# A change to a kernel

A Trainium2 kernel in raw Bass. Each change is traced through the code before it is run; then its result is given, and at the end why.

## The inputs

From the reference program:

~~~python
kernel_name = 'mk_cond_seq_d4_seqx_r4_331e31'
~~~

The reference program's inputs, by name, type and shape:

~~~text
x: float32 [16, 256, 256]
cond_1024: float32 [16, 256]
mask_BxS_bk0: bool [16, 256]
L0_cond_W_mod: float32 [256, 1536]
L0_cond_b_mod: float32 [1536]
L0_cond_W_qkv: float32 [256, 3072]
L0_cond_W_out: float32 [1024, 256]
L0_cond_b_out: float32 [256]
L0_cond_W1: float32 [256, 1024]
L0_cond_b1: float32 [1024]
L0_cond_W2: float32 [1024, 256]
L0_cond_b2: float32 [256]
L1_cond_norm1_w: float32 [256]
L1_cond_film1_w: float32 [256, 512]
L1_cond_film1_b: float32 [512]
L1_cond_q_w: float32 [256, 256]
L1_cond_q_b: float32 [256]
L1_cond_k_w: float32 [256, 256]
L1_cond_k_b: float32 [256]
L1_cond_v_w: float32 [256, 256]
L1_cond_v_b: float32 [256]
L1_cond_proj_w: float32 [256, 256]
L1_cond_proj_b: float32 [256]
L1_cond_norm2_w: float32 [256]
L1_cond_film2_w: float32 [256, 512]
L1_cond_film2_b: float32 [512]
L1_cond_mlp_w1: float32 [256, 1024]
L1_cond_mlp_b1: float32 [1024]
L1_cond_mlp_w2: float32 [1024, 256]
L1_cond_mlp_b2: float32 [256]
L2_cond_qkv_w: float32 [256, 768]
L2_cond_proj_w: float32 [256, 256]
L2_cond_proj_b: float32 [256]
L2_cond_fc1_w: float32 [256, 1024]
L2_cond_fc1_b: float32 [1024]
L2_cond_fc2_w: float32 [1024, 256]
L2_cond_fc2_b: float32 [256]
L2_cond_ada1_w: float32 [256, 256]
L2_cond_ada1_b: float32 [256]
L2_cond_ada2_w: float32 [256, 1536]
L2_cond_ada2_b: float32 [1536]
L3_cond_W_ada: float32 [256, 256]
L3_cond_b_ada: float32 [256]
L3_cond_ln1_g: float32 [256]
L3_cond_ln1_b: float32 [256]
L3_cond_Wqkv: float32 [3072, 256]
L3_cond_qn_g: float32 [64]
L3_cond_qn_b: float32 [64]
L3_cond_kn_g: float32 [64]
L3_cond_kn_b: float32 [64]
L3_cond_Wout: float32 [256, 1024]
L3_cond_mlp_g: float32 [256]
L3_cond_mlp_b: float32 [256]
L3_cond_Wgate: float32 [8, 256]
L3_cond_fc1s: float32 [8, 1024, 256]
L3_cond_b1s: float32 [8, 1024]
L3_cond_fc2s: float32 [8, 256, 1024]
L3_cond_b2s: float32 [8, 256]
~~~

## The kernel

This version passes the check below. Parts that the changes do not touch are left out, as marked.

~~~python
import math
from contextlib import ExitStack, contextmanager
import numpy as np
import concourse.bass as bass
from concourse import mybir
F32 = mybir.dt.float32
F32R = mybir.dt.float32r
U8 = mybir.dt.uint8
U32 = mybir.dt.uint32
I32 = mybir.dt.int32
ALU = mybir.AluOpType
ACT = mybir.ActivationFunctionType
# ... lines 13 to 232 left out
class Attention:
    def __init__(self, name, heads, d, scale, gated, norm, eps):
# ... lines 235 to 249 left out
        self.qknorm = name == "L3a"
        turns = [("qk", c) for c in range(self.chunks)] + [("v", n) for n in range(self.vpieces)]
        if self.qknorm:
            turns += [("norm", 0), ("norm", 1)]
        self.ln_step = min(6, self.units)
        for step in range(self.units + 1):
            if step == self.ln_step:
                turns.append(("ln", 0))
            if self.qknorm and step + 2 < self.units:
                turns.append(("norm", step + 2))
        if len(turns) % 2:
            turns.append(("spare", 0))
        self.turns = turns
# ... lines 263 to 266 left out
class Residual:
    def __init__(self, nc, dve, nm, n, s, bufs, g, eps):
        self.nc, self.dve, self.nm, self.n, self.s, self.bufs, self.g, self.eps = nc, dve, nm, n, s, bufs, g, eps
    def take(self, i, outs, gate, ready):
        nc, dve, s, (y, y2, stats, mv, ve, rstd, y_bias) = self.nc, self.dve, self.s, self.bufs
        dve.wait_ge(*ready)
        if self.nm[:2] in ("L0", "L2"):
            for t0, k, view in outs:
# ... lines 275 to 279 left out
                ins.then_inc(s["taken"], 1)
            dve.wait_ge(s["taken"], len(outs) * (i + 1))
            return
        dve.wait_ge(s["xh"], i + 1) if self.nm[:2] == "L1" else None
        for t0, k, view in outs:
            tile = self.g["x"][:, bass.ds(i * self.n + t0, k), :]
            nc.vector.tensor_tensor(tile, view, tile, ALU.add).then_inc(s["taken"], 1)
        dve.wait_ge(s["taken"], len(outs) * (i + 1))
# ... lines 288 to 316 left out
def attention(nc, t, g, a):
    qknorm, masked = a.qknorm, a.name == "L2a"
    nm, C, U, HN, OC = a.name, a.chunks, a.units, a.hn, a.oc
    NR = len(a.turns)
    AT = {turn: n for n, turn in enumerate(a.turns)}
# ... lines 322 to 324 left out
    COPY = a.turns[1] if C == 8 else a.turns[0]
    FOLD, HIGH, LOW = a.turns[3:6] if C == 8 else a.turns[1:4]
    OVER = {a.turns[6 + n]: [n] for n in range(a.pieces)} if C == 8 else {}
# ... lines 328 to 331 left out
    with semaphores(nc, nm) as sem, ExitStack() as ctx:
        sb = lambda n, s, d=F32: ctx.enter_context(nc.sbuf_tensor(f"{nm}_{n}", s, d))
        pb = lambda n: ctx.enter_context(nc.psum_tensor(f"{nm}_{n}", [P, 512], F32))
# ... lines 335 to 337 left out
        o_ps, sum_ps = pb("o"), pb("sum")
# ... lines 339 to 392 left out
        xm_done, xhi_done, xlo_done = sem("xm"), sem("xhi"), sem("xlo")
# ... lines 394 to 398 left out
        st_done, p_done, pv_done = sem("st"), sem("p"), sem("pv")
        rsum_done, rsum_hi_done, rsum_lo_done = sem("rsum"), sem("rsum_hi"), sem("rsum_lo")
        o_done, on_done, ohi_done, olo_done = sem("o_raw"), sem("on"), sem("ohi"), sem("olo")
        klo_done, sums_done, fold_done, over_done = sem("klo"), sem("sums"), sem("fold"), sem("over")
        out_done, taken = sem("out"), sem("taken")
        gate_in, ep_done, xh_done, ep_step = sem("gate_in"), sem("ep"), sem("xh"), sem("ep_step")
        passed = sem("passed")
        raw_done, sq_done, var_done, ln_done, rq_done = (sem(x) for x in ("raw", "sq", "var", "lnv", "rq"))
# ... lines 407 to 426 left out
        def _(sp):
# ... lines 428 to 436 left out
            elif nm == "L1a":
# ... lines 438 to 446 left out
        def _(pool):
# ... lines 448 to 457 left out
            def tail(j):
                if a.gated or nm == "L1a":
                    gated_wait(gate_in, (32 * j + 32 + (16 if nm == "L2a" else 0)) if a.gated else 16)
                    gated_wait(xn_done, j + 1)
                    tiles, row = g["x"][:, bass.ds(j * TT, TT), :], gate[:, 1 if a.gated else 0, :]
                    nc.gpsimd.tensor_tensor(tiles, tiles, row.unsqueeze(1).to_broadcast([P, TT, D]), ALU.add).then_inc(xh_done, 1)
                if nm == "L2a":
                    gated_wait(ve2_done, j + 1)
                    nc.gpsimd.tensor_tensor(rstd2[:], ve2[:], g["mhalf"][:, 0:TT], ALU.pow).then_inc(rstd2_done, 1)
# ... lines 467 to 485 left out
            else:
                next_tokens(0)
                with pool.Fori(1, B - 1) as i:
                    if a.one:
                        next_tokens(i)
                    tail(i - 1)
                    if not a.one:
                        next_tokens(i)
                tail(B - 2)
                tail(B - 1)
        @block.scalar
        def _(act):
# ... lines 498 to 512 left out
            def body(i, first, final):
                for kind, c in a.turns:
# ... lines 515 to 519 left out
                    if kind != "qk":
                        continue
                    bank = bank_of("qk", c)
                    act.wait_ge(turn_done, i * NR + AT["qk", c] + 1)
                    if qknorm:
# ... lines 525 to 527 left out
                        nc.scalar.activation(sq[:], bank[:], ACT.Square).then_inc(sq_done, 1)
                    elif nm == "L1a":
# ... lines 530 to 557 left out
                def exp(u):
                    for kt in range(TT):
# ... lines 560 to 563 left out
                        nc.scalar.activation(prob[:, u % 2, kt, 0:HN * N], st_ps[kt][:, 0:HN * N], ACT.Exp,
                                             scale=a.scale, bias=bias).then_inc(p_done, 1)
# ... lines 566 to 570 left out
                def outputs(u):
                    rows = o_rows(a, u)
                    act.wait_ge(pv_done, i * U + u + 1)
                    if a.one:
                        nc.scalar.activation(o_raw[:].rearrange("p c n -> p (c n)"), o_ps[:], ACT.Copy).then_inc(o_done, 1)
                    else:
                        nc.scalar.activation(o_raw[rows, u // a.upc, :], o_ps[rows, 0:N], ACT.Copy).then_inc(o_done, 1)
# ... lines 578 to 581 left out
                for step in range(U + 3):
# ... lines 583 to 590 left out
                    if step == LN_STEP and not final:
# ... lines 592 to 604 left out
        def _(pe):
# ... lines 606 to 620 left out
            def variances(i, c):
                pe.wait_ge(sq_done, i * C + c + 1)
# ... lines 623 to 627 left out
            def fold_sums(j):
                pe.wait_ge(sums_done, j + 1)
                mm(sum_ps[0:16, N:2 * N], g["fold"][:], sums[:], start=True, stop=True).then_inc(fold_done, 1)
# ... lines 631 to 641 left out
            def project(j, tiles=range(TT)):
                pe.wait_ge(olo_done, (j + 1) * a.pieces)
                for tt in tiles:
                    for c in range(OC):
                        last = three(o_ps[:, tt * D:(tt + 1) * D],
# ... lines 647 to 649 left out
            def body(i, first, final):
# ... lines 651 to 653 left out
                pe.wait_ge(xlo_done, i + 1)
                for kind, c in a.turns:
# ... lines 656 to 660 left out
                    if kind == "qk":
# ... lines 662 to 670 left out
                    elif kind == "v":
# ... lines 672 to 713 left out
                def scores_t(u):
# ... lines 715 to 717 left out
                    for kt in range(TT):
                        if u >= 1:
                            pe.wait_ge(p_done, 2 * (i * U + u) - 1 + kt)
# ... lines 721 to 733 left out
                def weighted(u):
                    if u or not first:
                        pe.wait_ge(o_done, i * U + u)
                    if u == 0 and not first:
                        pe.wait_ge(rsum_done, i)
                        pe.wait_ge(taken, i)
                    def products(kt, h):
                        hd = HN * u + h
                        ps = prob[:, u % 2, kt, h * N:(h + 1) * N]
                        if a.one:
                            for c in range(C):
                                mm(o_ps[:, c * N:(c + 1) * N], v[:, kt, c * P:(c + 1) * P], ps,
                                   start=(kt == 0 and c == 0), stop=(kt == TT - 1), skip_group_check=True)
                        else:
                            at = o_row(a, u, h)
                            mm(o_ps[at:at + a.vd, 0:N], v[:, kt, hd * a.vd:(hd + 1) * a.vd], ps,
                               start=(kt == 0), stop=(kt == TT - 1), skip_group_check=True)
                    def sum_rows(kt, h):
# ... lines 752 to 754 left out
                        return mm(sum_ps[32 * group:32 * group + wide, 0:N], g["head_sel"][:, 31 - u:31 - u + wide],
                                  prob[:, u % 2, kt, h * N:(h + 1) * N], start=opens, stop=(u == U - 1), skip_group_check=True)
                    for kt in range(TT):
                        pe.wait_ge(p_done, 2 * (i * U + u) + kt + 1)
# ... lines 759 to 775 left out
                for step in range(U + 2):
# ... lines 777 to 780 left out
                    if step == LN_STEP and final:
                        unused(AT["ln", 0])
                    elif step == LN_STEP:
# ... lines 784 to 803 left out
        def _(dve):
# ... lines 805 to 845 left out
            def x_lo(j):
                dve.wait_ge(xhi_done, j + 1)
                V.tensor_tensor(xt[1][:], xm[:], xt[0][:].bitcast(F32), ALU.subtract).then_inc(xlo_done, 1)
# ... lines 849 to 862 left out
            def copy_sums(j):
                dve.wait_ge(pv_done, j * U + U)
                V.tensor_copy(sums[:], sum_ps[:, 0:N]).then_inc(sums_done, 1)
            def sums_over(j):
                dve.wait_ge(fold_done, j + 1)
                V.reciprocal(rsum[:], sum_ps[0:a.heads, N:2 * N]).then_inc(rsum_done, 1)
# ... lines 869 to 889 left out
            res = Residual(nc, dve, nm, TT, {"step": ep_step, "taken": taken, "done": ep_done, "xh": xh_done, "ve2": ve2_done,
# ... lines 891 to 894 left out
            def take_projection(j):
                dve.wait_ge(out_done, TT * (j + 1))
                dve.wait_ge(olo_done, (j + 1) * a.pieces)
                res.take(j, [(0, TT, o_ps[:].rearrange("p (t d) -> p t d", d=D))], lambda t0, k: the_gate(k),
# ... lines 899 to 902 left out
            def body(i, first, final):
# ... lines 904 to 916 left out
                for n, (kind, c) in enumerate(a.turns):
                    if a.one and not final and n == 0:
                        moments(i + 1)
                    if a.one and not final and (kind, c) == ("v", 0):
# ... lines 921 to 933 left out
                    if kind == "qk" and qknorm:
                        dve.wait_ge(sq_done, i * C + c + 1)
                        dve.wait_ge(raw_done, i * C + c + 1)
                        dve.sem_inc(turn_free, 1)
                    elif kind == "qk":
# ... lines 939 to 947 left out
                    elif kind == "v":
# ... lines 949 to 1006 left out
                for step in range(U + 2):
                    if step < U:
                        maxes(step)
                    if step == LN_STEP and not final:
# ... lines 1011 to 1014 left out
                    elif step == LN_STEP:
# ... lines 1016 to 1028 left out
                    if final:
# ... lines 1030 to 1035 left out
                        x_lo(i + 1)
                if ("spare", 0) in AT:
                    unused(NR - 1)
            body(0, True, False)
            with dve.Fori(1, B - 1) as i:
                body(i, False, False)
            body(B - 1, False, True)
            copy_sums(B - 1)
            sums_over(B - 1)
            tail_rows(B - 1)
            for n in range(a.pieces):
                over(B - 1, n)
                o_low(B - 1, n)
            take_projection(B - 1)
            finish(B - 1)
def heads64(nc, t, g, nm):
    qknorm, gated = nm == "L3a", nm == "L0a"
    U, VP, PAIRS, EPS = 8, 4, 4, 1e-5
    cols = g["cols"]
    col = lambda n: cols[:, COL_AT[n]:COL_AT[n] + 1]
    with semaphores(nc, nm) as sem, ExitStack() as ctx:
        sb = lambda n, s, d=F32: ctx.enter_context(nc.sbuf_tensor(f"{nm}_{n}", s, d))
        pb = lambda n: ctx.enter_context(nc.psum_tensor(f"{nm}_{n}", [P, 512], F32))
        st_ps = [[pb(f"st{j}{h}") for h in range(2)] for j in range(2)]
# ... lines 1060 to 1066 stand in the diff
        wo = [sb(f"wo{j}", [P, U, D], F32R) for j in range(2)]
        spread = sb("spread", [P, U * P], F32R)
        sum_sel, neg64 = sb("sum_sel", [P, PAIRS, 32]), sb("neg64", [P, 64])
        xt = [sb(f"xt{j}", [P, KD, N], F32R) for j in range(2)]
        stats, mv, ve, rstd = sb("stats", [P, TT, 6]), sb("mv", [P, TT, 2]), sb("ve", [P, TT]), sb("rstd", [P, TT])
        qk_hi, qk_lo = sb("qk_hi", [P, U, 512], F32R), sb("qk_lo", [P, U, 512], F32R)
        v = sb("v", [P, TT, 1024])
        mx, shift = sb("mx", [P, 2, 2, TT]), sb("shift", [P, 4, 2, TT, 64], F32R)
        prob = sb("prob", [P, 4, 2, 512])
        rsum = sb("rsum", [P, N])
        rsum_hi, rsum_both = sb("rsum_hi", [P, N], F32R), sb("rsum_both", [P, N], F32R)
        low_row, sign = sb("low_row", [P, 1]), sb("sign", [P, 1])
        o_hi, o_lo, o32 = sb("o_hi", [P, 2, 512], F32R), sb("o_lo", [P, 2, 512], F32R), sb("o32", [P, 2, 512])
        xm, xn = prob[:, 2, 0, :].rearrange("p (k n) -> p k n", n=N), prob[:, 2, 1, :].rearrange("p (t d) -> p t d", d=D)
        if qknorm:
            raw = sb("raw", [P, U, 512])
            o_raw = raw[:, PAIRS:U, :]
            sq = prob[:, 0:2, :, :].rearrange("p s h n -> p (s h) n")
            lnv, rstdq = prob[:, 3, 0, :], prob[:, 3, 1, :]
            rq = [sb("rq", [P, 512], F32R)[:], shift[:, 2:4, :, :, :].rearrange("p s h t q -> p (s h t q)")]
            spread_q = sb("spread_q", [P, U * P], F32R)
            means, eps_col = sb("means", [P, 8, 8]), sb("eps_col", [P, 1])
        else:
            o_raw = sb("o_raw", [P, PAIRS, 512])[:]
# ... lines 1091 to 1097 left out
        ln_done, xm_done, xhi_done, xlo_done = sem("ln"), sem("xm"), sem("xhi"), sem("xlo")
        qk_done, qkhi_done, qklo_done, vps_done, v_done = (sem(x) for x in ("qk", "qkhi", "qklo", "vps", "v"))
        s_done, mx_done, shift_done, half_done, st_done, p_done = (sem(x) for x in ("s", "mx", "shift", "half", "st", "p"))
        pv_done, sums_done, o_done = sem("pv"), sem("sums"), sem("o")
        rsum_done, rsum_hi_done, both_done, halves_done = sem("rsum"), sem("rsum_hi"), sem("both"), sem("halves")
        over_done, on_done, ohi_done, olo_done = sem("over"), sem("on"), sem("ohi"), sem("olo")
        out_done, taken, gate_in, xh_done, ep_done = (sem(x) for x in ("out", "taken", "gate_in", "xh", "ep"))
        passed, passed_dve = sem("passed"), sem("passed_dve")
        if qknorm:
            summed, centred, consts = sem("summed"), sem("centred"), sem("consts")
            raw_done, sq_done, var_done, lnv_done, rstdq_done, rqhi_done, rqlo_done = (
# ... lines 1109 to 1158 left out
        def _(pool):
# ... lines 1160 to 1165 left out
            def tail(j):
                gated_wait(gate_in, 32 * j + 32)
                gated_wait(xn_done, j + 1)
                tiles, row = g["x"][:, bass.ds(j * TT, TT), :], gate[:, 1, :]
                nc.gpsimd.tensor_tensor(tiles, tiles, row.unsqueeze(1).to_broadcast([P, TT, D]), ALU.add).then_inc(xh_done, 1)
# ... lines 1171 to 1190 left out
                gated_wait(pv_done, PAIRS * i + p + 1)
                both = prob[:, 2 * p % 4:2 * p % 4 + 2, :, :]
                nc.gpsimd.tensor_tensor(both[:, :, :, 0:N], both[:, :, :, 0:N], both[:, :, :, N:2 * N], ALU.add).then_inc(halves_done, 1)
            if qknorm:
                gated_wait(made, 2 + 2 * PAIRS)
                def shift_of(i, u):
                    gated_wait(mx_done, 2 * (U * i + u) + 2)
                    nc.gpsimd.tensor_tensor(shift[:, u % 4, :, :, :], neg64[:].unsqueeze(1).unsqueeze(1).to_broadcast([P, 2, TT, 64]),
                                            mx[:, u % 2, :, :].unsqueeze(3).to_broadcast([P, 2, TT, 64]), ALU.mult).then_inc(shift_done, 1)
                def body(i):
                    for u in range(6):
                        shift_of(i, u)
                    halves(i, 0)
                    shift_of(i, 6)
                    shift_of(i, 7)
                    halves(i, 1)
                    halves(i, 2)
                token_rstd(1)
                body(0)
                output_weights()
                with pool.Fori(1, B - 1) as i:
                    token_rstd(i + 1)
                    body(i)
# ... lines 1214 to 1222 stand in the diff
                with pool.Fori(1, B - 1) as i:
                    token_rstd(i + 1)
                    body(i)
                body(B - 1)
        @block.scalar
        def _(act):
            A = nc.scalar.activation
            def x_hi(i):
                act.wait_ge(xm_done, i + 1)
                A(xt[0][:], xm, ACT.Copy).then_inc(xhi_done, 1)
            def row_high(j):
                act.wait_ge(rsum_done, j + 1)
                A(rsum_hi[:], rsum[:], ACT.Identity, scale=sign[:]).then_inc(rsum_hi_done, 1)
            def o_high(j, n):
                act.wait_ge(on_done, PAIRS * j + n + 1)
                if n >= 2:
                    act.wait_ge(out_done, PAIRS * j + n - 1)
                A(o_hi[:, n % 2, :], o32[:, n % 2, :], ACT.Copy).then_inc(ohi_done, 1)
            def body(i, first, final):
                def qk_high(c):
                    act.wait_ge(qk_done, U * i + c + 1)
                    A(qk_hi[:, c, :], qk_bank(c)[:], ACT.Copy).then_inc(qkhi_done, 1)
                def raw_copy(c):
                    act.wait_ge(qk_done, U * i + c + 1)
                    if c >= PAIRS and not first:
                        act.wait_ge(on_done, PAIRS * (i - 1) + c - PAIRS + 1)
                    A(raw[:, c, 0:N], qk_bank(c)[:, 0:N], ACT.Identity, scale=col("qn_g2"))
                    A(raw[:, c, N:2 * N], qk_bank(c)[:, N:2 * N], ACT.Identity, scale=col("kn_g2")).then_inc(raw_done, 1)
                    if c >= 4:
                        act.wait_ge(var_done, (U // 2) * i + (c - 4) // 2 + 1)
                    A(sq[:, c % 4, :], qk_bank(c)[:], ACT.Square).then_inc(sq_done, 1)
                def norm_rows(half):
                    act.wait_ge(var_done, (U // 2) * i + 2 * half + 2)
                    if half:
                        act.wait_ge(rqlo_done, 2 * i + 1)
                    elif first:
                        act.wait_ge(wv_done, 2)
                    A(lnv, sum_ps[:], ACT.Ln, bias=eps_col[:], scale=1.0 / 64).then_inc(lnv_done, 1)
                    act.wait_ge(lnv_done, 2 * i + half + 1)
                    A(rstdq, lnv, ACT.Exp, scale=-0.5).then_inc(rstdq_done, 1)
                    act.wait_ge(rstdq_done, 2 * i + half + 1)
                    A(rq[half], rstdq, ACT.Copy).then_inc(rqhi_done, 1)
                def qn_high(u):
                    act.wait_ge(qn_done, U * i + u + 1)
                    A(qk_hi[:, u, 0:N], raw[:, u, 0:N], ACT.Identity, bias=col("qn_b2"))
                    A(qk_hi[:, u, N:2 * N], raw[:, u, N:2 * N], ACT.Identity, bias=col("kn_b2")).then_inc(qkhi_done, 1)
                def v_copy(n):
                    tt, c0 = n % 2, 512 * (n // 2)
                    act.wait_ge(vps_done, VP * i + n + 1)
                    A(v[:, tt, c0:c0 + 512], v_bank(n)[:], ACT.Copy).then_inc(v_done, 1)
                def exp(u, h):
                    act.wait_ge(st_done, 2 * (U * i + u) + h + 1)
                    A(prob[:, u % 4, h, :], st_ps[u % 2][h][:], ACT.Exp, scale=64 ** -0.5).then_inc(p_done, 1)
                def output(p):
                    act.wait_ge(pv_done, PAIRS * i + p + 1)
                    if qknorm:
                        act.wait_ge(qklo_done, U * i + PAIRS + p + 1)
                    A(o_raw[:, p, :], o_ps[:], ACT.Copy).then_inc(o_done, 1)
                for c in range(U):
                    if c == 1 and not first:
                        row_high(i - 1)
                    if qknorm and c >= 3 and c < 7 and not first:
                        o_high(i - 1, c - 3)
                    if not qknorm and c >= 4 and not first:
                        o_high(i - 1, c - 4)
                    if qknorm:
                        raw_copy(c)
                        if c == 4:
                            norm_rows(0)
                        if c >= 6:
                            qn_high(c - 6)
                    else:
                        qk_high(c)
                if qknorm:
                    v_copy(0)
                    norm_rows(1)
                    qn_high(2)
# ... lines 1300 to 1305 stand in the diff
                for p in range(PAIRS + 1):
                    if p == 1 and not final:
                        act.wait_ge(xlo_done, i + 2)
                    if p < PAIRS:
                        exp(2 * p, 0)
                        exp(2 * p, 1)
                        exp(2 * p + 1, 0)
# ... lines 1313 to 1323 stand in the diff
                            qn_high(6)
                            qn_high(7)
            if qknorm:
                nc.scalar.preload_act_table_set("natural_log_exp_and_others")
            x_hi(0)
            act.wait_ge(rows_made, 2)
            for n, (_, src, hi, _) in enumerate(pieces):
                if qknorm:
                    act.wait_ge(centred, n + 1)
                else:
                    act.wait_ge(landed[n], 16)
                A(hi, src, ACT.Copy).then_inc(hi_done, 1)
            for k in range(KD):
                act.wait_ge(v_landed[k], 16)
                A(wv[0][:, k, :], v_stage[k], ACT.Copy).then_inc(wv_hi, 1)
            act.wait_ge(spread_in, SPREADS)
            ins = A(spread[:], spread32, ACT.Copy)
            if qknorm:
                ins = A(spread_q[:], spread_q32, ACT.Copy)
                act.wait_ge(consts, 1)
            ins.then_inc(spread_done, 1)
            act.wait_ge(spread_done, 1)
            body(0, True, False)
            with act.Fori(1, B - 1) as i:
# ... lines 1348 to 1353 left out
        def _(pe):
# ... lines 1355 to 1359 left out
            def transposes(j):
                pe.wait_ge(xn_done, j + 1)
                for k in range(KD):
                    for tt in range(TT):
                        last = nc.tensor.transpose(sum_ps[:, k * N + tt * P:k * N + (tt + 1) * P],
                                                   xn[:, tt, k * P:(k + 1) * P], g["ident"][:])
                last.then_inc(ln_done, 1)
            def over(j, n):
                bank = s_ps[n % 2]
                if n == 0:
                    pe.wait_ge(both_done, j + 1)
                if n >= 2:
                    pe.wait_ge(on_done, PAIRS * j + n - 1)
                for h in range(2):
                    c = 2 * n + h
                    last = mm(bank[:, h * N:(h + 1) * N], spread[:, c * P:(c + 1) * P], rsum_both[:], start=True, stop=True)
                last.then_inc(over_done, 1)
            def project(j, n):
                pe.wait_ge(olo_done, PAIRS * j + n + 1)
                if n == 0:
                    pe.wait_ge(o_done, PAIRS * (j + 1))
                for tt in range(TT):
                    for h in range(2):
                        c, at = 2 * n + h, h * N + tt * P
                        last = three(o_ps[:, tt * D:(tt + 1) * D], [o[:, n % 2, at:at + P] for o in (o_hi, o_lo)],
                                     [w[:, c, :] for w in wo], c == 0 and tt == 0, c == U - 1)
# ... lines 1386 to 1396 stand in the diff
                                         [w[j][:, k, c * P:(c + 1) * P] for j in range(2)],
                                         [xt[j][:, k, :] for j in range(2)], k == 0, k == KD - 1)
                    last.then_inc(qk_done, 1)
                def variances(r):
                    pe.wait_ge(sq_done, U * i + 2 * r + 2)
                    if r == 0 and not final:
                        pe.wait_ge(xm_done, i + 2)
                    elif r == 0:
                        pe.wait_ge(rsum_done, i)
                    elif r == 2:
                        pe.wait_ge(lnv_done, 2 * i + 1)
                    for half in range(2):
                        for e in range(2):
                            at = 64 * half + 32 * e
                            last = mm(sum_ps[at:at + 32, :], g["pair_sel"][:, 30 - 2 * r:62 - 2 * r], sq[:, (2 * r + e) % 4, :],
                                      start=(r == 0), stop=(r == U // 2 - 1), skip_group_check=True)
                    last.then_inc(var_done, 1)
                def values(n):
# ... lines 1415 to 1425 stand in the diff
                                     [wv[j][:, k, c0:c0 + 512] for j in range(2)], k == 0, k == KD - 1)
                    last.then_inc(vps_done, 1)
                def qk_scale(u):
                    if first and u == 0:
                        pe.wait_ge(spread_done, 1)
                    if u in (0, 4):
                        pe.wait_ge(rqlo_done, 2 * i + 1 + u // 4)
                    if u == 0:
                        pe.wait_ge(sq_done, U * i + 3)
                    elif u == 1:
                        pe.wait_ge(sq_done, U * i + 5)
                    elif u in (5, 7):
                        pe.wait_ge(v_done, VP * i + (u - 3) // 2)
                    else:
                        pe.wait_ge(qn_done, U * i + {2: 1, 3: 2, 4: 3, 6: 4}[u])
                    mm(scale_bank(u)[:], spread_q[:, u * P:(u + 1) * P], rq[u // 4], start=True, stop=True).then_inc(scale_done, 1)
                def scores(u):
                    if qknorm:
                        pe.wait_ge(qkhi_done, U * i + u + 1)
                    if u:
                        pe.wait_ge(mx_done, 2 * (U * i + u))
                    elif not first:
                        pe.wait_ge(on_done, PAIRS * i)
# ... lines 1449 to 1454 left out
                def scores_t(u):
                    if u >= 2:
                        pe.wait_ge(p_done, 2 * (U * i + u) - 2)
                    elif qknorm:
# ... lines 1459 to 1461 left out
                    if qknorm:
                        pe.wait_ge(qklo_done, U * i + u + 1)
# ... lines 1464 to 1491 left out
                def column_part(p):
# ... lines 1493 to 1496 left out
                    for u in (2 * p, 2 * p + 1):
                        pe.wait_ge(p_done, 2 * (U * i + u) + 2)
                        for kt in range(TT):
                            for h in range(2):
                                hd = 2 * u + h
                                last = mm(o_ps[rows(h), (u % 2) * N:(u % 2 + 1) * N], v[:, kt, hd * 64:(hd + 1) * 64],
# ... lines 1503 to 1505 left out
                def sums(p, halved):
                    if halved:
                        pe.wait_ge(halves_done, 3 * i + p + 1)
                    else:
                        pe.wait_ge(p_done, 2 * (U * i + 2 * p) + 4)
                    for kt in range(1 if halved else TT):
                        for odd in range(2):
                            for h in range(2):
                                at = 64 * odd + 32 * h
                                last = mm(sum_ps[at:at + 32, 0:N], sum_sel[:, p, :],
                                          prob[:, (2 * p + odd) % 4, h, kt * N:(kt + 1) * N],
                                          start=(p == 0), stop=(p == 2), skip_group_check=True)
                    if p == 2:
                        last.then_inc(sums_done, 1)
                def last_over(n):
                    if not first:
                        over(i - 1, n)
                def last_project(n):
                    if not first:
                        project(i - 1, n)
                def next_norm():
                    if not final:
                        if not first:
# ... lines 1529 to 1536 stand in the diff
                    qk(3)
                    last_over(1)
                    next_norm()
                    qk(4)
                    last_project(0)
                    variances(0)
                    variances(1)
                    last_over(2)
                    qk(5)
                    last_over(3)
                    qk(6)
                    qk_scale(0)
                    last_project(1)
                    qk_scale(1)
                    qk(7)
                    qk_scale(2)
                    variances(2)
                    if first:
                        pe.wait_ge(wv_done, 2)
                    values(0)
                    variances(3)
                    qk_scale(3)
                    scores(0)
                    last_project(2)
                    values(1)
                    scores(1)
# ... lines 1563 to 1570 stand in the diff
                        if c >= 4:
                            last_over(c - 4)
                        if c == 4:
                            next_norm()
                        if c >= 6:
                            last_project(c - 6)
                        qk(c)
                    if first:
                        pe.wait_ge(wv_done, 2)
                    values(0)
                    last_project(2)
                    scores(0)
                    values(1)
# ... lines 1584 to 1594 stand in the diff
            transposes(0)
            pe.wait_ge(pre, 2)
            pe.wait_ge(made, 2 + 2 * PAIRS)
            pe.wait_ge(lo_done, 4)
            body(0, True, False)
            pe.wait_ge(spread_done, 1)
            pe.wait_ge(wo_done, 2)
            with pe.Fori(1, B - 1) as i:
                body(i, False, False)
            body(B - 1, False, True)
            for n in range(PAIRS):
                over(B - 1, n)
                if n >= 2:
                    project(B - 1, n - 2)
            project(B - 1, 2)
            project(B - 1, 3)
        @block.vector
        def _(dve):
            V = nc.vector
            tile = lambda j: g["x"][:, bass.ds(j, 1), :].squeeze(1)
            column = lambda row, i: g["mod"][:, row, bass.ds(i, 1)]
            def moments(j):
                for tt in range(TT):
# ... lines 1618 to 1630 left out
            def modulate(j):
                dve.wait_ge(ln_done, j + 1)
                at = MOD_AT[nm]
                for k in range(KD):
                    ins = V.tensor_scalar(xm[:, k, :], sum_ps[:, k * N:(k + 1) * N], column(at + k, j),
                                          column(at + 2 + k, j), ALU.mult, ALU.add)
                ins.then_inc(xm_done, 1)
            def x_low(j):
                dve.wait_ge(xhi_done, j + 1)
                V.tensor_tensor(xt[1][:], xm, xt[0][:].bitcast(F32), ALU.subtract).then_inc(xlo_done, 1)
            def reciprocals(j):
                dve.wait_ge(sums_done, j + 1)
                V.reciprocal(rsum[:], sum_ps[:, 0:N]).then_inc(rsum_done, 1)
# ... lines 1644 to 1656 left out
            def take(j):
                dve.wait_ge(out_done, PAIRS * (j + 1))
                parts = o_ps[:].rearrange("p (t d) -> p t d", d=D)
                tiles = g["x"][:, bass.ds(j * TT, TT), :]
                if gated:
                    dve.wait_ge(gate_in, 32 * j + 32)
                    V.tensor_tensor(y[:], parts, gate[:, 0, :].unsqueeze(1).to_broadcast([P, TT, D]), ALU.mult).then_inc(taken, 1)
                else:
                    V.tensor_tensor(tiles, parts, tiles, ALU.add).then_inc(taken, 1)
            def add(j):
                dve.wait_ge(taken, j + 1)
# ... lines 1668 to 1670 left out
            def body(i, first, final):
                def qk_low(c):
                    dve.wait_ge(qkhi_done, U * i + c + 1)
                    V.tensor_tensor(qk_lo[:, c, :], qk_bank(c)[:], qk_hi[:, c, :].bitcast(F32), ALU.subtract).then_inc(qklo_done, 1)
# ... lines 1675 to 1677 left out
                def qn_low(u):
                    dve.wait_ge(qkhi_done, U * i + u + 1)
                    for part, name in ((0, "qn_b2"), (1, "kn_b2")):
                        at = slice(part * N, part * N + N)
                        ins = V.scalar_tensor_tensor(qk_lo[:, u, at], raw[:, u, at], col(name), qk_hi[:, u, at].bitcast(F32),
                                                     ALU.add, ALU.subtract)
                    ins.then_inc(qklo_done, 1)
# ... lines 1685 to 1705 left out
                if not final:
# ... lines 1707 to 1711 left out
                if not final:
                    normalise(i + 1)
                if qknorm:
                    last_over(0)
                    last_over(1)
                    if not final:
# ... lines 1718 to 1726 left out
                    qn_low(0)
                    qk_scaled(1)
                    qn_low(1)
# ... lines 1730 to 1735 left out
                        qk_scaled(u)
                else:
                    qk_low(1)
                    qk_low(2)
                    if not final:
                        modulate(i + 1)
                    qk_low(3)
                    last_over(0)
                    qk_low(4)
                    last_over(1)
                    last_o_low(0)
                    qk_low(5)
                    last_over(2)
                    last_o_low(1)
                    qk_low(6)
                    last_over(3)
                    last_o_low(2)
                    qk_low(7)
                    last_o_low(3)
                    maxes(0)
                    maxes(1)
                for p in range(PAIRS):
                    if p + 1 < PAIRS:
# ... lines 1759 to 1768 stand in the diff
                    if p == 1 and gated and not first:
                        add(i - 1)
            if qknorm:
                V.memset(eps_col[:], EPS).then_inc(consts, 1)
            V.tensor_reduce(low_row[:], g["ident"][:].rearrange("p (q r) -> p q r", r=32)[:, :, PAIRS:2 * PAIRS], AX.XY, ALU.add).then_inc(rows_made, 1)
            dve.wait_ge(rows_made, 1)
            V.tensor_scalar(sign[:], low_row[:], -2.0, 1.0, ALU.mult, ALU.add).then_inc(rows_made, 1)
            moments(0)
            normalise(0)
            modulate(0)
            x_low(0)
            def remainder(n):
                dve.wait_ge(hi_done, n + 1)
                V.tensor_tensor(pieces[n][3], pieces[n][1], pieces[n][2].bitcast(F32), ALU.subtract).then_inc(lo_done, 1)
            for n, (_, src, _, _) in enumerate(pieces):
                if qknorm:
                    heads = src.rearrange("p (h d) -> p h d", d=64)
                    dve.wait_ge(landed[n], 16)
                    V.tensor_reduce(means[:, n, :], heads, AX.X, ALU.add).then_inc(summed, 1)
                    dve.wait_ge(summed, n + 1)
                    V.scalar_tensor_tensor(heads, means[:, n, :].unsqueeze(2).to_broadcast([P, 8, 64]), -1.0 / 64, heads,
                                           ALU.mult, ALU.add).then_inc(centred, 1)
                    if n:
# ... lines 1792 to 1810 left out
def heads16(nc, t, g):
    nm, U, PIECES, EPS, VW = "L2a", 4, 2, 1e-5, 512
    MASK_HIGH, MASK_LOW = float(2 ** 100), float(2 ** 77)
    with semaphores(nc, nm) as sem, ExitStack() as ctx:
        sb = lambda n, s, d=F32: ctx.enter_context(nc.sbuf_tensor(f"{nm}_{n}", s, d))
        pb = lambda n: ctx.enter_context(nc.psum_tensor(f"{nm}_{n}", [P, 512], F32))
        st_ps = [[pb(f"st{j}{h}") for h in range(2)] for j in range(2)]
        s_ps = [pb("s0"), pb("s1")]
        o_ps, x_ps = pb("o"), pb("x")
# ... lines 1820 to 1844 left out
        xn_done, ln_done, xhi_done, xlo_done, aug_done = (sem(x) for x in ("xn", "ln", "xhi", "xlo", "aug"))
        qk_done, qkhi_done, qklo_done, vps_done, v_done = (sem(x) for x in ("qk", "qkhi", "qklo", "vps", "v"))
        s_done, mx_done, mxt_done, shift_done, st_done, p_done = (sem(x) for x in ("s", "mx", "mxt", "shift", "st", "p"))
        pv_done, o_done, sums_done = sem("pv"), sem("o"), sem("sums")
        rsum_done, rsum_hi_done, rsum_lo_done = sem("rsum"), sem("rsum_hi"), sem("rsum_lo")
        over_done, on_done, ohi_done, olo_done, out_done = (sem(x) for x in ("over", "on", "ohi", "olo", "out"))
        taken, stats_done, aggr_done, ve_done, rstd_done, y_step, xh_done = (sem(x) for x in (
            "taken", "stats", "aggr", "ve", "rstd", "y_step", "xh"))
# ... lines 1853 to 1883 left out
        def _(pool):
# ... lines 1885 to 1930 left out
            def body(i, first, final, more):
# ... lines 1932 to 1934 left out
                if not final:
# ... lines 1936 to 1948 left out
        def _(act):
# ... lines 1950 to 1962 left out
            def body(i, first, final):
                for u in range(U):
                    for w in (2 * u, 2 * u + 1):
                        for h in range(2):
                            act.wait_ge(st_done, 4 * U * i + 2 * w + h + 1)
                            A(prob[:, 2 * (w % 2) + h, :], st_ps[w % 2][h][:], ACT.Exp, scale=0.25).then_inc(p_done, 1)
# ... lines 1969 to 1975 left out
                    if u == 0 or not final:
                        qk_high(U * i + u + 3, (u + 3) % U, 0)
                    if u == 0 and not final:
# ... lines 1979 to 1981 left out
                    if u % 2:
                        act.wait_ge(pv_done, PIECES * i + u // 2 + 1)
                        A(o_raw[:, u // 2, :], o_ps[:], ACT.Copy).then_inc(o_done, 1)
# ... lines 1985 to 2004 left out
        def _(pe):
# ... lines 2006 to 2017 left out
            def gather_sums(j):
# ... lines 2019 to 2022 left out
                last.then_inc(sums_done, 1)
# ... lines 2024 to 2040 left out
            def qk(c, bank):
                for part, w in ((0, wq), (1, wk)):
                    for k in range(KD):
                        three(ring[bank][:, part * N:(part + 1) * N], [w[j][:, k, 4 * c:4 * c + 4, :] for j in range(2)],
                              [xt[j][:, k, :] for j in range(2)], k == 0 and part == 0, False)
                mm(ring[bank][:], aug_sel[:], aug[:], start=False, stop=True).then_inc(qk_done, 1)
# ... lines 2047 to 2058 left out
            def body(i, first, final):
# ... lines 2060 to 2068 left out
                def values():
                    for tt in range(TT):
                        for k in range(KD):
                            last = three(v_ps[:, tt * N:(tt + 1) * N], [xt[j][:, k, tt * P:(tt + 1) * P] for j in range(2)],
                                         [w[:, k, :, :] for w in wv], k == 0, k == KD - 1)
                    last.then_inc(vps_done, 1)
                def weighted(u):
                    for kt in range(TT):
                        for h in range(4):
                            last = mm(o_ps[32 * h:32 * h + 32, (u % 2) * N:(u % 2 + 1) * N], v[:, kt, 4 * u + h, :],
# ... lines 2079 to 2081 left out
                for u in range(U):
                    slot = U * i + u
                    ahead, beyond = not final or u < U - 1, not final or u < U - 2
                    pe.wait_ge(shift_done, slot + 1)
                    if not final or u < 2:
                        pe.wait_ge(qklo_done, slot + 3)
# ... lines 2088 to 2092 left out
                    if u == 1 and not final:
                        pe.wait_ge(xlo_done, i + 2)
                    if u == 3 and not first:
                        pe.wait_ge(taken, i)
# ... lines 2097 to 2102 left out
                    if u == 0:
                        pe.wait_ge(p_done, 4 * slot + 2)
                        values()
                    if u == 1 and not first:
                        pe.wait_ge(p_done, 4 * slot + 3)
                        over(i - 1, 0)
                        over(i - 1, 1)
                    if u == 0 or not final:
                        pe.wait_ge(p_done, 4 * slot + 1)
                        if u == 1:
                            pe.wait_ge(aug_done, i + 2)
                        qk((u + 3) % U, 0)
# ... lines 2115 to 2122 left out
                    if u == 0 and not final:
                        pe.wait_ge(p_done, 4 * slot + 3)
                        transposes(i + 1)
                    if u == 2 and not first:
                        pe.wait_ge(p_done, 4 * slot + 4)
                        project(i - 1, 0)
                        project(i - 1, 1)
                    pe.wait_ge(p_done, 4 * slot + 4)
# ... lines 2131 to 2140 left out
            pe.wait_ge(xlo_done, 1)
            pe.wait_ge(aug_done, 1)
            for c in range(3):
                qk(c, c)
# ... lines 2145 to 2165 left out
        def _(dve):
            V = nc.vector
            def x_low(j):
                dve.wait_ge(xhi_done, j + 1)
                V.tensor_tensor(xt[1][:].rearrange("p k n -> p (k n)"), xt_ps[:], xt[0][:].rearrange("p k n -> p (k n)").bitcast(F32),
                                ALU.subtract).then_inc(xlo_done, 1)
            def reciprocals(j):
                dve.wait_ge(sums_done, j + 1)
# ... lines 2174 to 2183 left out
            def take(j):
                dve.wait_ge(out_done, PIECES * (j + 1))
                dve.wait_ge(y_step, 3 * j)
                V.tensor_tensor(y[:], y_ps[:].rearrange("p (t d) -> p t d", d=D),
                                y_bias[:].unsqueeze(1).to_broadcast([P, TT, D]), ALU.add).then_inc(taken, 1)
            def moments(j):
                dve.wait_ge(taken, j + 1)
# ... lines 2191 to 2198 left out
            def qk_low(chunk, c, bank):
                dve.wait_ge(qkhi_done, chunk + 1)
                V.tensor_tensor(qk_lo[:, c, :], ring[bank][:], qk_hi[:, c, :].bitcast(F32), ALU.subtract).then_inc(qklo_done, 1)
# ... lines 2202 to 2206 left out
            def shift(slot, u):
                dve.wait_ge(mxt_done, slot + 1)
                dve.wait_ge(qklo_done, slot + 1)
                V.tensor_tensor(qk_lo[:, u, 0:N], qk_lo[:, u, 0:N].bitcast(F32), x_ps[:, 0:N], ALU.add).then_inc(shift_done, 1)
            def body(i, first, final):
                for u in range(U):
                    slot = U * i + u
                    ahead = not final or u < U - 1
# ... lines 2215 to 2233 left out
                    if u == 0 or not final:
                        qk_low(U * i + u + 3, (u + 3) % U, 0)
                    if u == 0 and not final:
# ... lines 2237 to 2269 left out
def mlp(nc, t, g, nm, norm, eps):
    gated = nm != "L1m"
    late = nm == "L2m"
    with semaphores(nc, nm) as sem, ExitStack() as ctx:
        sb = lambda n, s, d=F32: ctx.enter_context(nc.sbuf_tensor(f"{nm}_{n}", s, d))
        pb = lambda n: ctx.enter_context(nc.psum_tensor(f"{nm}_{n}", [P, 512], F32))
# ... lines 2276 to 2291 left out
        tp_done, xm_done, xhi_done, xlo_done = sem("tp"), sem("xm"), sem("xhi"), sem("xlo")
# ... lines 2293 to 2295 left out
        passed_dve, taken = sem("passed_dve"), sem("taken")
# ... lines 2297 to 2383 left out
        def _(pe):
# ... lines 2385 to 2398 left out
            def body(i, more):
                pe.wait_ge(xlo_done, i + 1)
# ... lines 2401 to 2421 left out
        def _(dve):
# ... lines 2423 to 2452 left out
            def modulate(j):
# ... lines 2454 to 2465 left out
                V.tensor_tensor(xt[1][:], xm[:], xt[0][:].bitcast(F32), ALU.subtract).then_inc(xlo_done, 1)
            dve.sem_inc(down_free, 1)
            res = Residual(nc, dve, nm, T4, {"step": ep_step, "taken": taken, "done": ep_done, "xh": xh_done, "ve2": ve2_done,
# ... lines 2469 to 2505 left out
def route(nc, t, g, out, moe):
    with semaphores(nc, "r") as sem, ExitStack() as ctx:
        sb = lambda n, s, d=F32: ctx.enter_context(nc.sbuf_tensor(f"r_{n}", s, d))
        pb = lambda n: ctx.enter_context(nc.psum_tensor(f"r_{n}", [P, 512], F32))
# ... lines 2510 to 2723 left out
def experts(nc, t, g, out, moe):
    nm = "moe"
    with semaphores(nc, nm) as sem, ExitStack() as ctx:
        sb = lambda n, s, d=F32: ctx.enter_context(nc.sbuf_tensor(f"{nm}_{n}", s, d))
        pb = lambda n: ctx.enter_context(nc.psum_tensor(f"{nm}_{n}", [P, 512], F32))
# ... lines 2729 to 2742 left out
        tp_done, xm_done, xhi_done, xlo_done = sem("tp"), sem("xm"), sem("xhi"), sem("xlo")
# ... lines 2744 to 2830 left out
        def _(pe):
# ... lines 2832 to 2843 left out
            def body(e, more):
                pe.wait_ge(w1_lo, e + 1)
                pe.wait_ge(xlo_done, e + 1)
# ... lines 2847 to 2868 left out
        def _(dve):
# ... lines 2870 to 2886 left out
            def modulate(e):
# ... lines 2888 to 2894 left out
                V.tensor_tensor(xt[1][:], xm[:], xt[0][:].bitcast(F32), ALU.subtract).then_inc(xlo_done, 1)
# ... lines 2896 to 3049 left out
~~~

## The check

Each version is built for the chip and then run in the instruction-level simulator with its race detector on. The run must end, and the outputs must be finite and agree with the reference within bounds. A version can fail by a data race, a semaphore race, a deadlock, NaN or inf, wrong values, a read of memory that it has not written, or a refusal by the build. The simulator fills memory that was never written with NaN and refuses most reads of bytes that still belong to an earlier tile.

## Change 1, to the kernel above

~~~diff
--- before.py
+++ after.py
@@ -1060,7 +1060,7 @@
         s_ps = [pb("s0"), pb("s1")]
         o_ps, sum_ps = pb("o"), pb("sum")
         turns = st_ps[0] + st_ps[1]
-        v_bank = lambda n: ((turns[3], turns[1]) if qknorm else (turns[0], turns[1]))[n] if n < 2 else (o_ps, sum_ps)[n - 2]
+        v_bank = lambda n: ((turns[3], turns[1]) if qknorm else (turns[0], turns[1]))[n] if n < 2 else ((sum_ps, o_ps) if qknorm else (o_ps, sum_ps))[n - 2]
         qk_bank = lambda c: turns[(c if c < 6 else 2 * c - 5) % 4 if qknorm else c % 4]
         scale_bank = lambda u: turns[(2, 0, 2, 0, 2, 3, 0, 1)[u]]
         wq, wk, wv = ([sb(f"{n}{j}", [P, KD, 1024], F32R) for j in range(2)] for n in ("wq", "wk", "wv"))
@@ -1214,9 +1214,9 @@
                 body(B - 1)
             else:
                 def body(i):
-                    tail(i)
                     for p in range(3):
                         halves(i, p)
+                    tail(i)
                 token_rstd(1)
                 body(0)
                 output_weights()
@@ -1300,6 +1300,7 @@
                     v_copy(1)
                     for u in range(3, 6):
                         qn_high(u)
+                    v_copy(2)
                 else:
                     v_copy(0)
                     v_copy(1)
@@ -1313,11 +1314,12 @@
                     if p:
                         output(p - 1)
                     else:
-                        v_copy(2)
+                        v_copy(3 if qknorm else 2)
                     if p < PAIRS:
                         exp(2 * p + 1, 1)
                     if p == 0:
-                        v_copy(3)
+                        if not qknorm:
+                            v_copy(3)
                         if not final:
                             x_hi(i + 1)
                         if qknorm:
@@ -1386,11 +1388,11 @@
                 last.then_inc(out_done, 1)
             rows = lambda h: slice(64 * h, 64 * h + 64)
             def body(i, first, final):
-                def qk(c):
+                def qk(c, j=i):
                     if first and c == 4:
                         pe.wait_ge(lo_done, 8)
                     if c >= 4:
-                        pe.wait_ge(sq_done if qknorm else qklo_done, U * i + ((1, 2, 4, 6)[c - 4] if qknorm else c - 3))
+                        pe.wait_ge(sq_done if qknorm else qklo_done, U * j + ((1, 2, 4, 6)[c - 4] if qknorm else c - 3))
                     for part, w in ((0, wq), (1, wk)):
                         for k in range(KD):
                             last = three(qk_bank(c)[:, part * N:(part + 1) * N],
@@ -1415,11 +1417,12 @@
                     tt, c0 = n % 2, 512 * (n // 2)
                     if n < 2:
                         pe.wait_ge(sq_done if qknorm else qklo_done, U * i + n + (7 if qknorm else 5))
-                    elif n == 2 and not first:
-                        pe.wait_ge(taken, i)
-                    elif n == 3 and qknorm:
+                    elif n == 2 and qknorm:
                         pe.wait_ge(lnv_done, 2 * i + 2)
-                    elif n == 3 and not final:
+                    elif n == (3 if qknorm else 2):
+                        if not first:
+                            pe.wait_ge(taken, i)
+                    elif not final:
                         pe.wait_ge(xm_done, i + 2)
                     for k in range(KD):
                         last = three(v_bank(n)[:], [xt[j][:, k, tt * P:(tt + 1) * P] for j in range(2)],
@@ -1529,8 +1532,9 @@
                             pe.wait_ge(rsum_done, i)
                         transposes(i + 1)
                 pe.wait_ge(xlo_done, i + 1)
+                if first:
+                    qk(0)
                 if qknorm:
-                    qk(0)
                     qk(1)
                     qk(2)
                     last_over(0)
@@ -1563,8 +1567,8 @@
                     for u in range(4, U):
                         qk_scale(u)
                     last_project(3)
+                    values(2)
                 else:
-                    qk(0)
                     qk(1)
                     qk(2)
                     for c in range(3, U):
@@ -1584,11 +1588,16 @@
                     scores(1)
                     last_project(3)
                 row_part(0)
-                values(2)
+                if not qknorm:
+                    values(2)
                 values(3)
                 for p in range(1, PAIRS):
                     row_part(p)
                     column_part(p - 1)
+                if not final:
+                    pe.wait_ge(xlo_done, i + 2)
+                    pe.wait_ge(p_done, 2 * (U * i + 6) + 1)
+                    qk(0, i + 1)
                 sums(3, False)
                 column_part(3)
                 sums(2, True)
@@ -1759,10 +1768,11 @@
                         maxes(2 * p + 2)
                     if p == 0 and not first:
                         take(i - 1)
+                    if qknorm and p < 3:
+                        qn_low(2 * p + 2)
                     if p + 1 < PAIRS:
                         maxes(2 * p + 3)
                     if qknorm and p < 3:
-                        qn_low(2 * p + 2)
                         qn_low(2 * p + 3)
                     if p == 0 and not final:
                         x_low(i + 1)
~~~

### Trace

1. The hunks, in order.
 - `v_bank`: for qknorm, V piece 2 moves to `sum_ps` and piece 3 to `o_ps`.
 - Pool, non-qknorm `body`: `tail(i)` moves behind the three `halves`.
 - ACT: for qknorm, `v_copy(2)` follows `qn_high(5)`, and `v_copy(3)` takes the slot of the old `v_copy(2)`. The non-qknorm order is kept.
 - PE `qk(c, j=i)`: the `c >= 4` wait now counts with `j`.
 - PE `values`: waits on `lnv_done`, `taken` and `xm_done` are redistributed.
 - PE: `qk(0)` at the head of the body runs only when `first`.
 - PE: qknorm `values(2)` is moved before `row_part(0)`.
 - PE tail: when not final, waits on `xlo_done` and `p_done`, then `qk(0, i + 1)`, ahead of `sums(3, False)`, `column_part(3)` and `sums(2, True)`.
 - DVE: `qn_low(2p+2)` moves ahead of `maxes(2p+3)`.

2. V banks, qknorm. Piece 2 writes `sum_ps` after `pe.wait_ge(lnv_done, 2 * i + 2)`. The second `A(lnv, sum_ps[:], ACT.Ln, ...)` is the last reader of `variances(3)`, so the bank is free. Piece 3 writes `o_ps` and waits `taken >= i` when not first, which covers the `take(i-1)` read of the projection. At i=0 there is no projection. For non-qknorm, n=2 keeps `taken` and n=3 keeps `xm_done >= i+2`. Each bank has its proper wait.

3. Can ACT now stall on `v_copy(2)` before `exp(0,0)`? On PE, `values(2)` sits behind `last_project(3)`, just as `row_part(0)` already did. Its only own wait is `lnv_done`, raised by `norm_rows(1)`, which ACT runs before `qn_high(2)`. `v_copy` order stays 0, 1, 2, 3, so `qk_scale(5)` and `qk_scale(7)` still wait for `v_done` 4i+1 and 4i+2, given by copies 0 and 1. No cycle appears. `x_hi(i+1)` still comes after `v_copy(3)`, so `xt` is not overwritten under `values(3)`.

4. The `qn_low` move. `qn_low(2)` needs `qkhi_done` 8i+3, from an ACT instruction ahead of the exps. The order of `qklo_done` increments is unchanged. `qn_low(6)` needs `qn_high(6)`, done on ACT at p=0, while DVE asks at p=2. `output(p)` waits `qklo_done` 8i+4+p+1, which is now met sooner. This closes on `qn_low`'s own `dve.wait_ge(qkhi_done, U * i + u + 1)`.

5. Pool `tail` after `halves`. `halves(i, 2)` waits for `pv_done` 4i+3, and PE's `column_part(2)` has no printed need of `xh_done` of the same i. The use `add(i - 1)` comes one body later. No printed line makes a circle.

6. Count of the early `qk(0)`. Body 0 issues `qk(0)` and later `qk(0, 1)`; each middle body issues `qk(0, i+1)`; the final body issues none, and its own came from body B-2. So `qk_done` still rises by 8 per batch, all from PE. After `qk(0, 1)` it is 9, which `raw_copy(0)` of batch 1 waits for as 8*1+0+1. The count is right.

7. The bank of the early `qk(0)`. `qk_bank(0)` is `turns[0]`, that is `st_ps[0][0]`. Its last reader in batch i is `exp(6, 0)`. For i=0 that exp raises `p_done` to 13, and the new wait is 2*6+1 = 13. `xlo_done >= i+2` covers both `xt` halves. The PSUM write is guarded.

8. What did the old position of `qk(0)` order besides? It came after `sums(2, True)` on PE, so its `qk_done` told ACT that all reads of `prob` in batch i were over. Now the increment comes before those reads. Which ACT lines rest on it? In qknorm, batch 1, c=0 runs `raw_copy(0)`: `act.wait_ge(qk_done, U * i + c + 1)`, two writes to `raw`, then `A(sq[:, c % 4, :], qk_bank(c)[:], ACT.Square)`. Further waits there apply only for `c >= 4`.

9. Where is `sq[:, 0, :]`? `sq = prob[:, 0:2, :, :].rearrange("p s h n -> p (s h) n")`, so index 0 is `prob[:, 0, 0, 0:512]`. And `sums(2, True)` reads `prob[:, (2 * p + odd) % 4, h, kt * N:...]` with p=2, odd=0, h=0, kt=0: slot 4 % 4 = 0, giving `prob[:, 0, 0, 0:256]`. The same bytes.

10. Does another ACT wait hold the write back? The last steps of ACT in batch 0 are at p=4: `output(3)` waits `pv_done >= 4`, which `column_part(3)` gives. PE runs `column_part(3)` before `sums(2, True)`, so that wait proves nothing about the sums. `row_high(0)` waits `rsum_done`, which does follow `sums_done`, but it runs at `c == 1`, after `raw_copy(0)`. `o_high` starts at c=3. Nothing on the printed path from `output(3)` to the Square waits for `sums_done` or `halves_done`.

11. Can PE order it instead? `sums(2, True)` waits `halves_done >= 3`; no wait there concerns the Square, and the Square has no wait on PE beyond `qk_done` 9 and `pv_done` 4. So PE's read of `prob` slot 0 and ACT's write to it are unordered. The Trainium skill's architecture page says that engines run in parallel and synchronize only through semaphores, so ACT's place in time settles nothing.

12. A second pair on the same bytes: Pool's `halves(0, 2)` does `tensor_tensor(both[:, :, :, 0:N], ...)` into slots 0 and 1. Its completion reached ACT formerly by `halves_done`, then `sums(2, True)`, then `qk(0)`. Now that chain is cut too; `halves(i, 2)` waits only `pv_done` 4i+3, and ACT does not wait for `halves_done` on the printed path.

13. Later chunks: `raw_copy(1)` waits for `qk(1)`, issued in the next body after `sums(2, True)`, so `sq[:, 1, :]` is still ordered. Only chunk 0 is exposed. In non-qknorm, `qk_high(0)` writes `qk_hi[:, 0, :]`, whose score reads precede `qk(0, i+1)` on PE; no `prob` alias is touched by ACT there.

14. Weighing. The bank swap, the counts and the moved `qn_low` hold. The early `qk(0, i+1)` releases `raw_copy(0)` of the next batch while `sums(2, True)` may still read, and `halves(i, 2)` may still write, `prob` slot 0. The missing order exists on every schedule at the first batch boundary of the qknorm block. Wrong sums would follow only in an unlucky timing, so the race is the expected first report.

Verdict before the run: it fails with a data race (chance of passing: 6 in 100).

### Result

The version failed with a data race.

~~~text
RaceCondition: Single-core race (core 0)
WRITE(L3a_prob) without proper synchronization with prior op READ(L3a_prob) which is PE instruction #15991, but this WRITE is only synchronized with PE instructions through #15990.
Prior Instruction I-9834 :  PE Matmult wait:S[L3a_halves]>=3 out=[dt.float32@L3a_sum_set:[[512, 32], [1, 256]]] in=[dt.float32@L3a_prob_set:[[4096, 128], [1, 256]], dt.float32@L3a_sum_sel_set+64:[[128, 128], [1, 32]]] start_tensor_calc=False stop_tensor_calc=True tile_size=(128, 32) tile_position=(0, 0) 
Current Instruction I-8979 : ACT Activation out=[dt.float32@L3a_prob_set:[[4096, 128], [1, 512]]] in=[dt.float32@L3a_st00_set:[[512, 128], [1, 512]], 0, 1, 0] func=ActivationFunctionType.Square  update:S[L3a_sq]++1
~~~

## Trying a fix

Step 10 of the trace found it: PE #15991, I-9834 with `S[L3a_halves]>=3`, is the slot 0 read in `sums(2, True)`, and ACT I-8979 is the Square of `raw_copy(0)`. ACT needs `sums_done >= i` there, which covers Pool's write of step 12 through PE's wait.

~~~diff
--- before.py
+++ after.py
@@ -1251,4 +1251,6 @@
                     if c >= 4:
                         act.wait_ge(var_done, (U // 2) * i + (c - 4) // 2 + 1)
+                    elif c == 0 and not first:
+                        act.wait_ge(sums_done, i)
                     A(sq[:, c % 4, :], qk_bank(c)[:], ACT.Square).then_inc(sq_done, 1)
                 def norm_rows(half):
~~~

`sums_done` rises once per batch on the last matmul of `sums(2, True)`, so count i closes batch i - 1. That matmul depends on `pv_done` and `halves_done`, not on the next `raw_copy(0)`, so no cycle forms, and the next increment comes after this batch's exps. The early `qk(0, i + 1)` stays. The remaining risk is another order, in left-out DVE lines, that rested on the old `qk(0)`; a wait in the likely early `reciprocals` should cover it. Chance of passing: 80 in 100.

The patched version passed the check.

The run confirms that the one added wait lets the kernel pass; the patched version was not run on a chip. It cures the fault: `sums_done` at count i orders the read and, through PE's wait on `halves_done`, Pool's write. The early `qk(0, i + 1)` and both raw copies of chunk 0 stay free of the wait. The forecast's "likely early `reciprocals`" was a guess at left-out DVE lines, and no hunk was tested alone.

## Why change 1 failed

The rule that decides it is the message's: a write must be ordered after the prior read. Before the change `qk(0)` stood in the next body, behind `sums(2, True)`, so the increment of `qk_done` vouched for those reads. The skill's architecture page says that unsynced concurrent access to the same memory is a real hazard, so a chip could sum overwritten probabilities; not run.

The trace in hindsight. Steps 8 to 11 decided it, and the message names exactly their pair. Recounted: `qk_done` 9, `p_done` 13 and slot 4 % 4 = 0 all hold.

Step 8 is too wide in "Now the increment comes before those reads" (all reads of `prob`): of the reads in batch i, only those of `sums(3, False)`, `column_part(3)` and `sums(2, True)` follow `qk(0, i + 1)`; `column_part(0)` to `column_part(2)` precede it.

Step 4's "now met sooner" holds only for `output(0)` and `output(2)`, which wait for `qn_low(4)` and `qn_low(6)`; `qn_low(5)` and `qn_low(7)`, for `output(1)` and `output(3)`, still stand behind `maxes(2 * p + 3)` and the even `qn_low`.

Step 12's second pair, Pool's `halves(i, 2)` writing slot 0, is not in the message. The patched version orders it: `halves_done` 3i+3, then `sums(2, True)`, then `sums_done`.

Step 5 leans on left-out lines of `add`, step 10 on the unprinted `pv_done` increment, step 13 on the unprinted score reads.

To carry over. When a producer is hoisted above other work on its queue, list every consumer whose wait on its semaphore also vouched for that work, or for another engine's work that it had waited for. Check through buffer aliases such as `sq` in `prob` whether the consumer writes bytes which that work may still read or write, or reads bytes which it may still write.
